# A change to a kernel

A Trainium2 kernel in raw Bass. Each change is traced through the code before it is run; then its result is given, and at the end why.

## The inputs

From the reference program:

~~~python
kernel_name = 'mk_seq_preln_d1_jaxref_r8_e7e0e7'
~~~

The reference program's inputs, by name, type and shape:

~~~text
L0_attn_x: float32 [8, 512, 128]
L0_attn_Wq: float32 [128, 1024]
L0_attn_bq: float32 [1024]
L0_attn_Wkv: float32 [128, 2048]
L0_attn_bkv: float32 [2048]
L0_attn_Wo: float32 [1024, 128]
L0_attn_bo: float32 [128]
L0_ffn_w1s: float32 [128, 512]
L0_ffn_w2s: float32 [128, 512]
L0_ffn_w3s: float32 [512, 128]
L0_ffn_W1: float32 [8, 128, 512]
L0_ffn_W2: float32 [8, 128, 512]
L0_ffn_W3: float32 [8, 512, 128]
L0_ffn_Wg: float32 [128, 8]
~~~

## The kernel

This version passes the check below. Parts that the changes do not touch are left out, as marked.

~~~python
from contextlib import ExitStack
import concourse.bass as bass
from concourse import mybir
F32 = mybir.dt.float32
F32R = mybir.dt.float32r
BF16 = mybir.dt.bfloat16
F16 = mybir.dt.float16
U32 = mybir.dt.uint32
I32 = mybir.dt.int32
ALU = mybir.AluOpType
ACT = mybir.ActivationFunctionType
AX_X = mybir.AxisListType.X
P = 128
BATCH, SEQ, EMB = 8, 512, 128
HEADS, DHEAD = 16, 64
HALF = DHEAD // 2
GROUP = P // HALF
GROUPS = HEADS // GROUP
QT = SEQ // P
UNITS = [[(0, 0), (1, 0), (1, 1)], [(2, k) for k in range(3)], [(3, k) for k in range(4)]]
NU = len(UNITS)
STEPS = GROUP * NU
BSTEPS = GROUPS * STEPS
GW = GROUP * DHEAD
TILES = BATCH * QT
EPS = 1e-5
EXPERTS, INTER = 8, 512
TOKENS = BATCH * SEQ
ROW = EMB + 1
NOBODY = TOKENS
RTILES = TILES + EXPERTS - 1
SLOTS = RTILES * P
CHUNK = INTER // P
RING = 8
AHEAD = 2
NEG = -1e30
X_UP = 2.0 ** 12
V_DOWN = 2.0 ** -16
KA, KB, QA, QB, OT0, OT1, V01, V23, WO, BACK, LNT, LN2, LG = range(13)
SLOT_OF = {QB: 0, OT0: 1, OT1: 2, LG: 3, BACK: 3, V01: 4, V23: 5, LNT: 6, WO: 7, QA: 8, KA: 9, KB: 10, LN2: 11}
FIRST_CHUNKS = 10
def chunks_of(hg, last=False):
    kinds = [OT0, OT1, WO]
    kinds += [] if last and hg == GROUPS - 1 else [QB, V01, V23]
    kinds += [] if last and hg >= GROUPS - 2 else [KA, KB, QA]
    kinds += {1: [BACK, LN2], 2: [LG] if last else [LG, LNT]}.get(hg, [])
    return sorted(kinds, key=lambda k: (SLOT_OF[k], -k))
def chunks_before(hg, kind, last=False):
    return sum(len(chunks_of(i, last)) for i in range(hg)) + chunks_of(hg, last).index(kind)
CHUNKS_PER_BATCH = sum(len(chunks_of(i)) for i in range(GROUPS))
assert CHUNKS_PER_BATCH % 2 == 0
def chunk_at(b, hg, kind, last=False):
    n = chunks_before(hg, kind, last)
    return FIRST_CHUNKS + CHUNKS_PER_BATCH * b + n, (FIRST_CHUNKS + n) % 2
def first_chunk(m):
    return m, m % 2
def end_chunk(i):
    m, bank = chunk_at(BATCH - 1, GROUPS - 1, WO, True)
    return m + 1 + i, (bank + 1 + i) % 2
def attention(nc, ctx, x, wqk, wv, wo, bqk, bv, bo, tables, x_res, xn2, logits, xt2_all, zeros_to, consts):
    def sb(name, shape, dt):
        return ctx.enter_context(nc.sbuf_tensor(name, shape, dt))
    def sem(name):
        return ctx.enter_context(nc.semaphore(name))
    NG = GROUPS
    w_raw = sb("aw_raw", [P, NG * (4 * P + GW)], F32)
    wqk_hi = sb("wqk_hi", [P, NG, 4, P], F16)
    wqk_lo = sb("wqk_lo", [P, NG, 4, P], F16)
# ... lines 69 to 88 left out
    rstd = sb("rstd", [P, QT], F32)
    xn = sb("xn", [P, QT, EMB], F32)
    stats2 = sb("stats2", [P, QT, 6], F32)
    mv2 = sb("mv2", [P, QT, 2], F32)
    veps2 = sb("veps2", [P, QT], F32)
    rstd2 = sb("rstd2", [P, QT], F32)
    xn2_t = sb("xn2_t", [P, QT, EMB], F32)
    xt2 = sb("xt2", [P, SEQ], F32)
    wg_s = sb("wg_s", [P, EXPERTS], F32)
    xt_hi = sb("xt_hi", [P, SEQ], F16)
    xt_lo = sb("xt_lo", [P, SEQ], F16)
    k_half = sb("k_half", [P, 2, SEQ], F32)
    qa_half = sb("qa_half", [P, SEQ], F32)
    prod = sb("prod", [P, 2, 2, 2, SEQ], F32)
    rot = sb("rot", [P, 2, 2, SEQ], F32)
    halves = sb("halves", [P, 2, 4, SEQ], F32R)
    stack = [sb(f"stack{h}", [P, 3, SEQ], F32R) for h in range(GROUP)]
    v_parts = sb("v_parts", [P, 2, 2, QT, GW], F16)
    w_sum = sb("w_sum", [P, 2], F32)
    ones_f = sb("ones_f", [P, P], F32)
# ... lines 109 to 117 left out
    def w_piece(k):
        hi, lo, g0, g1 = w_pieces[k]
        first, wide = (0, 4 * P) if hi is wqk_hi else (NG * 4 * P, GW)
        flat = (lambda t: t[:, g0:g1, :, :].rearrange("p g k m -> p (g k m)")) if hi is wqk_hi else (
            lambda t: t[:, g0:g1, :].rearrange("p g m -> p (g m)"))
        return flat(hi), flat(lo), w_raw[:, first + g0 * wide:first + g1 * wide]
# ... lines 124 to 132 left out
    with ExitStack() as pctx:
        ps_s = pctx.enter_context(nc.psum_tensor("ps_s", [P, 2, 512], F32))
        ps_pt = pctx.enter_context(nc.psum_tensor("ps_pt", [P, 2, 512], F32))
        ps_o = pctx.enter_context(nc.psum_tensor("ps_o", [P, 2, 2, GW], F32))
        ps_m = pctx.enter_context(nc.psum_tensor("ps_m", [P, 2, 512], F32))
# ... lines 138 to 149 left out
        xt_h = sem("xt_h")
        xt_l = sem("xt_l")
        chunk = sem("chunk")
# ... lines 153 to 197 left out
        def tiles_of(u):
            blocks = UNITS[u]
            return [(i, slice(P * min(n for n, b in enumerate(blocks) if b[0] == i),
                              P * (1 + max(n for n, b in enumerate(blocks) if b[0] == i))))
                    for i in sorted({b[0] for b in blocks})]
        def place(j):
            return j % NU, (j % STEPS) // NU, (j // STEPS) % 2
        @block.sync
        def _(sp):
            xr = x.rearrange("b (t p) e -> p (b t) e", p=P)
            sp.dma_start(x_res[:, QT:2 * QT, :], xr[:, 0:QT, :]).then_inc(in_x0, 16)
            sp.dma_start(w_raw[:, 0:4 * NG * P], wqk).then_inc(in_qkv, 16)
            sp.dma_start(w_raw[:, 4 * NG * P:4 * NG * P + NG * GW], wv).then_inc(in_qkv, 16)
            sp.dma_start(ident[:, :], tables["ident"]).then_inc(in_qkv, 16)
            sp.dma_start(bqk_s[:, :, :], bqk).then_inc(in_qkv, 16)
# ... lines 213 to 237 left out
            def save_xn2(b):
                dst = xn2[:, bass.ds(b * QT, QT), 0:EMB] if isinstance(b, int) else xn2_slot(b)
                x_off = b * (P * SEQ) if isinstance(b, int) else sp.snap(b * (P * SEQ))
                sp.wait_ge(ln2, 13 * b + 13)
                sp.dma_start(dst, xn2_t[:, :, :]).then_inc(xn2_saved, 16)
                x_dst = bass.AP(tensor=xt2_all.tensor, offset=x_off, ap=[[SEQ, P], [1, SEQ]])
                sp.wait_ge(xt2d, b + 1)
                sp.dma_start(x_dst, xt2[:, :]).then_inc(xt2_saved, 16)
            def xn2_slot(b):
                full = xn2[:, 0:QT, 0:EMB]
                return bass.AP(tensor=full.tensor, offset=sp.snap(b * (QT * ROW)), ap=[list(a) for a in full.ap])
            def batch(b, last):
                for hg in range(NG - 1 if last else NG):
                    for h in range(GROUP):
                        stack_head(NG * b + hg + 1, h)
                    if hg == 1:
                        save_xn2(b)
# ... lines 255 to 267 left out
        def _(pool):
# ... lines 269 to 277 left out
            def rstd_of(b):
                if 0 < b:
                    pool.wait_ge(ln, 13 * b + 8)
                    nc.gpsimd.tensor_scalar(veps[:, :], mv[:, :, 1], EPS, X_UP ** -2, ALU.add, ALU.mult).then_inc(ln, 1)
                pool.wait_ge(ln, 13 * b + 9)
                nc.gpsimd.tensor_tensor(rstd[:, :], veps[:, :], mhalf[:, :], ALU.pow).then_inc(ln_rstd, 1)
            def rstd2_of(b):
                if b < BATCH:
                    pool.wait_ge(ln2, 13 * b + 8)
                    nc.gpsimd.tensor_scalar(veps2[:, :], mv2[:, :, 1], EPS, 1.0, ALU.add, ALU.mult).then_inc(ln2, 1)
                pool.wait_ge(ln2, 13 * b + 9)
                nc.gpsimd.tensor_tensor(rstd2[:, :], veps2[:, :], mhalf[:, :], ALU.pow).then_inc(ln2_rstd, 1)
            def normalised(out, slot, mv, rstd, ln, ln_rstd, n):
                pool.wait_ge(ln_rstd, n + 1)
                xs = x_res[:, bass.ds(slot * QT, QT), :]
                by_row = lambda a: a.unsqueeze(2).broadcast_to([P, QT, EMB])
                nc.gpsimd.tensor_tensor(out[:, :, :], xs, by_row(mv[:, :, 0]), ALU.subtract).then_inc(ln, 2)
                pool.wait_ge(ln, 13 * n + 11)
                nc.gpsimd.tensor_tensor(out[:, :, :], out[:, :, :], by_row(rstd[:, :]), ALU.mult).then_inc(ln, 2)
            def norm_rows(n):
                rstd_of(n)
                pool.wait_ge(xt_h, n)
                normalised(xn, n + 1, mv, rstd, ln, ln_rstd, n)
            def norm2_rows(b):
                rstd2_of(b)
                pool.wait_ge(xn2_saved, 16 * b + 16)
                pool.wait_ge(xt2_saved, 16 * b + 16)
                normalised(xn2_t, b, mv2, rstd2, ln2, ln2_rstd, b)
            def k_products(G):
                for ab in range(2):
                    pool.wait_ge(kbd, 2 * G + ab + 1)
                    nc.gpsimd.tensor_tensor(prod[:, 0, ab, :, :], k_half[:, ab:ab + 1, :].broadcast_to([P, 2, SEQ]),
                                            rope[:, 0, ab, :, :], ALU.mult).then_inc(kmul, 1)
            def q_first(G):
                pool.wait_ge(qad, G - 1)
                pool.wait_ge(radd, 2 * G)
                nc.gpsimd.tensor_tensor(prod[:, 1, 0, :, :], qa_half[:, :].unsqueeze(1).broadcast_to([P, 2, SEQ]),
                                        rope[:, 1, 0, :, :], ALU.mult).then_inc(qam, 1)
            def rotate(G, kq):
                if kq:
                    pool.wait_ge(qam, G)
                pool.wait_ge(qmul if kq else kmul, G + 3 if kq else 2 * G + 2)
                pool.wait_ge(rlo, 2 * (G - 1) + kq + 1)
                nc.gpsimd.tensor_tensor(rot[:, kq, :, :], prod[:, kq, 0, :, :], prod[:, kq, 1, :, :],
                                        ALU.add).then_inc(radd, 1)
            def k_low(G):
                pool.wait_ge(rhi, 2 * G + 1)
                nc.gpsimd.tensor_tensor(halves[:, :, 3, :], rot[:, 0, :, :], halves[:, :, 0, :].bitcast(F32),
                                        ALU.subtract).then_inc(rlo, 1)
            def q_low(G):
                pool.wait_ge(rhi, 2 * G + 2)
                nc.gpsimd.tensor_tensor(halves[:, :, 2, :], rot[:, 1, :, :], halves[:, :, 1, :].bitcast(F32),
                                        ALU.subtract).then_inc(rlo, 1)
            def group_work(G, norm=None, norm2=None, next_k=True):
                rotate(G, 1)
                k_low(G)
                if norm is not None:
                    norm_rows(norm)
                q_low(G)
                if norm2 is not None:
                    norm2_rows(norm2)
                if next_k:
                    q_first(G + 1)
                    k_products(G + 1)
                    rotate(G + 1, 0)
            def batch(b, last):
                for hg in range(NG):
                    if not (last and hg == NG - 1):
                        group_work(NG * b + hg + 1, b + 1 if hg == 1 and not last else None,
                                   b if hg == 1 else None, not (last and hg == NG - 2))
            rstd_of(0)
            pool.wait_ge(roped, 2)
            k_products(0)
            k_products(1)
            rotate(1, 0)
            for b in range(BATCH):
                batch(b, b == BATCH - 1)
            rstd2_of(BATCH)
        @block.scalar
        def _(act):
            act.sem_inc(expd, 3)
            act.wait_ge(in_qkv, 64)
            squares = rot[:, :, :, :].rearrange("p k h s -> p (k h s)").bitcast(BF16)
            nc.scalar.activation(squares[:, 0:NG * (4 * P + GW)], w_raw[:, :], ACT.Square, accum_out=w_sum[:, 0:1]).then_inc(wsum, 1)
            def w_high(k):
                hi, _, raw = w_piece(k)
                nc.scalar.activation(hi, raw, ACT.Copy, scale=w_up).then_inc(wsplit_hi, 1)
            def xt_high(b, at):
                m, bank = at
                act.wait_ge(chunk, m + 1)
                nc.scalar.copy(xt_hi[:, :], ps_m[:, bank, :]).then_inc(xt_h, 1)
            def xt2_copy(b, at):
                m, bank = at
                act.wait_ge(chunk, m + 1)
                act.wait_ge(xt2_saved, 16 * b + 16)
                nc.scalar.copy(xt2[:, :], ps_m[:, bank, :]).then_inc(xt2d, 1)
            def high(G, kq, first):
                act.wait_ge(radd, 2 * G + kq + 1)
                if not first:
                    for h in range(GROUP):
                        act.wait_ge(stacked[h], 64 * G)
                nc.scalar.copy(halves[:, :, kq, :], rot[:, kq, :, :]).then_inc(rhi, 1)
            def k_bias(G, ab, hg, at, first):
                m, bank = at
                act.wait_ge(chunk, m + 1)
                if not first:
                    act.wait_ge(kmul, 2 * (G - 1) + ab + 1)
                nc.scalar.activation(k_half[:, ab, :], ps_m[:, bank, :], ACT.Identity, bias=bqk_s[:, hg, ab:ab + 1]).then_inc(kbd, 1)
            def q_bias(G, hg, at):
                m, bank = at
                act.wait_ge(chunk, m + 1)
                act.wait_ge(qam, G - 1)
                nc.scalar.activation(qa_half[:, :], ps_m[:, bank, :], ACT.Identity, bias=bqk_s[:, hg, QA:QA + 1]).then_inc(qad, 1)
            def v_first(G, c, par, at, first):
                m, bank = at
                act.wait_ge(chunk, m + 1)
                if not first:
                    act.wait_ge(pvd, STEPS * (G - 1) + 3)
                nc.scalar.activation(v_parts[:, par, 0, 2 * c:2 * c + 2, :].rearrange("p t d -> p (t d)"), ps_m[:, bank, :],
                                     ACT.Copy, scale=V_DOWN).then_inc(v1, 1)
            def exp(n, j):
                u, h, par = place(j)
                act.wait_ge(maxed, n + 1)
                act.wait_ge(turned, n + 1)
                for i, cols in tiles_of(u):
                    last = nc.scalar.activation(probs[u][:, cols], ps_s[:, j % 2, cols], ACT.Exp, bias=negmax[:, par, i, h:h + 1],
                                                accum_out=rowsum[:, par, i, h:h + 1])
                last.then_inc(expd, 1)
            def pt_high(n, j):
                u = j % NU
                act.wait_ge(turned, n + 4)
                act.wait_ge(pvd, n + 1)
                nc.scalar.copy(pt_hi[u][:, :, :].rearrange("p k q -> p (k q)"),
                               ps_pt[:, j % 2, 0:len(UNITS[u]) * P]).then_inc(pthi, 1)
            def ot_copy(c, at):
                m, bank = at
                act.wait_ge(chunk, m + 1)
                nc.scalar.copy(ot_hi[:, :, 2 * c:2 * c + 2, :].rearrange("p f t q -> p f (t q)"),
                               ps_m[:, bank, :].rearrange("p (f q) -> p f q", f=2)).then_inc(otd, 1)
            def batch(b, last):
                for hg in range(NG):
                    tail = last and hg == NG - 1
                    G = NG * b + hg + 1
                    for t in range(STEPS):
                        j = STEPS * hg + t
                        if not (last and j + 2 >= BSTEPS):
                            exp(BSTEPS * b + j + 2, j + 2)
                        if not (last and j + 1 >= BSTEPS):
                            pt_high(BSTEPS * b + j + 1, j + 1)
                        for c in range(2):
                            if t == SLOT_OF[(OT0, OT1)[c]]:
                                ot_copy(c, chunk_at(b, hg, OT0 + c, last))
                        if not tail:
                            for c in range(2):
                                if t == SLOT_OF[(V01, V23)[c]]:
                                    v_first(G, c, (hg + 1) % 2, chunk_at(b, hg, (V01, V23)[c]), False)
                            if t == 2:
                                high(G, 0, False)
                            if t == 4:
                                high(G, 1, False)
                        if t == SLOT_OF[QA] and not (last and hg >= NG - 2):
                            q_bias(G + 1, (hg + 2) % NG, chunk_at(b, hg, QA))
                        for kind in (KA, KB):
                            if t == SLOT_OF[kind] and not (last and hg >= NG - 2):
                                k_bias(G + 1, kind, (hg + 2) % NG, chunk_at(b, hg, kind), False)
                        if hg == 1 and t == SLOT_OF[LN2]:
                            xt2_copy(b, chunk_at(b, hg, LN2))
                        if hg == 2 and not last and t == SLOT_OF[LNT]:
                            xt_high(b + 1, chunk_at(b, hg, LNT))
# ... lines 447 to 478 left out
        def _(dve):
# ... lines 480 to 485 left out
            def ln_stats(slot, n, stats, mv, ln):
                xs = x_res[:, bass.ds(slot * QT, QT), :]
                for t in range(QT):
                    nc.vector.bn_stats(stats[:, t, :], xs[:, t, :]).then_inc(ln, 1)
                dve.wait_ge(ln, 13 * n + 4)
                nc.vector.memset(wait_pad[:, :], 0.0)
                for t in range(QT):
                    nc.vector.bn_aggr(mv[:, t, :], stats[:, t, :]).then_inc(ln, 1)
            def ln_veps(n, mv, veps, ln, shrink):
                dve.wait_ge(ln, 13 * n + 8)
                nc.vector.tensor_scalar(veps[:, :], mv[:, :, 1], EPS, shrink, ALU.add, ALU.mult).then_inc(ln, 1)
            def ln_apply(slot, n, out, mv, rstd, ln, ln_rstd):
                dve.wait_ge(ln_rstd, n + 1)
                xs = x_res[:, bass.ds(slot * QT, QT), :]
                for t in range(QT):
                    nc.vector.tensor_scalar(out[:, t, :], xs[:, t, :], mv[:, t, 0:1], rstd[:, t:t + 1],
                                            ALU.subtract, ALU.mult).then_inc(ln, 1)
            def take_logits(b, at):
                m, bank = at
                dve.wait_ge(chunk, m + 1)
                nc.vector.tensor_copy(logits[:, bass.ds(b * QT, QT), :].rearrange("p t e -> p (t e)"),
                                      ps_m[:, bank, 0:QT * EXPERTS]).then_inc(lgd, 1)
            def xt_low(b, bank):
                dve.wait_ge(xt_h, b + 1)
                nc.vector.tensor_tensor(xt_lo[:, :], ps_m[:, bank, :], xt_hi[:, :], ALU.subtract).then_inc(xt_l, 1)
            def q_products(G, ab, hg, at, first):
                m, bank = at
                dve.wait_ge(chunk, m + 1)
                if not first:
                    dve.wait_ge(radd, 2 * G)
                nc.vector.scalar_tensor_tensor(
                    out=prod[:, 1, ab, :, :], in0=ps_m[:, bank, :].rearrange("p (o s) -> p o s", o=1).broadcast_to([P, 2, SEQ]),
                    scalar=bqk_s[:, hg, QA + ab:QA + ab + 1], in1=rope[:, 1, ab, :, :],
                    op0=ALU.add, op1=ALU.mult).then_inc(qmul, 1)
            def scales(k, norm, done, ready):
                dve.wait_ge(done, 1)
                n = [expo[:, k, i:i + 1] for i in range(6)]
# ... lines 523 to 533 left out
                dve.wait_ge(ready, 6)
                nc.vector.tensor_scalar(down[:, k:k + 1], n[4], 23, None, ALU.logical_shift_left).then_inc(ready, 1)
                nc.vector.tensor_scalar(up[:, k:k + 1], n[5], 23, None, ALU.logical_shift_left).then_inc(ready, 1)
                dve.wait_ge(ready, 8)
            def w_low(k):
                hi, lo, raw = w_piece(k)
                dve.wait_ge(wsplit_hi, k + 1)
                nc.vector.scalar_tensor_tensor(out=lo, in0=raw, scalar=w_up, in1=hi, op0=ALU.mult, op1=ALU.subtract).then_inc(wsplit, 1)
            def v_low(G, c, par, bank):
                dve.wait_ge(v1, 2 * G + c + 1)
                vp = v_parts[:, par, :, 2 * c:2 * c + 2, :].rearrange("p k t d -> p k (t d)")
                nc.vector.scalar_tensor_tensor(out=vp[:, 1, :], in0=ps_m[:, bank, :], scalar=V_DOWN, in1=vp[:, 0, :],
                                               op0=ALU.mult, op1=ALU.subtract).then_inc(v2, 1)
            def rowmax(n, j):
                u, h, par = place(j)
                dve.wait_ge(scored, n + 1)
                for i, cols in tiles_of(u):
                    last = nc.vector.tensor_reduce(negmax[:, par, i, h:h + 1], ps_s[:, j % 2, cols], AX_X, ALU.max, negate=True)
                last.then_inc(maxed, 1)
            def pt_low(n, j):
                u = j % NU
                dve.wait_ge(pthi, n + 1)
                nc.vector.tensor_tensor(pt_lo[u][:, :, :].rearrange("p k q -> p (k q)"), ps_pt[:, j % 2, 0:len(UNITS[u]) * P],
                                        pt_hi[u][:, :, :].rearrange("p k q -> p (k q)"), ALU.subtract).then_inc(ptlo, 1)
            def reciprocals(g, par):
                dve.wait_ge(expd, STEPS * g + STEPS + 3)
                nc.vector.reciprocal(recip[:, :, :], rowsum[:, par, :, :]).then_inc(rec, 1)
                dve.wait_ge(rec, g + 1)
            def normalise(g, c):
                dve.wait_ge(pvd, STEPS * g + (STEPS - NU + 1 if c == 0 else STEPS) + 3)
                nc.vector.tensor_tensor(
                    o_sb[:, 2 * c:2 * c + 2, :].rearrange("p t (h d) -> p (t h) d", d=DHEAD),
                    ps_o[:, c, :, :].rearrange("p t (h d) -> p (t h) d", d=DHEAD),
                    recip[:, 2 * c:2 * c + 2, :].rearrange("p t h -> p (t h)").unsqueeze(2).broadcast_to([P, 2 * GROUP, DHEAD]),
                    ALU.mult).then_inc(normed, 1)
            def ot_low(G, c, at):
                m, bank = at
                dve.wait_ge(otd, 2 * G + c + 1)
                hi = ot_hi[:, :, 2 * c:2 * c + 2, :].rearrange("p f t q -> p f (t q)")
                nc.vector.tensor_tensor(ot_lo[:, :, 2 * c:2 * c + 2, :].rearrange("p f t q -> p f (t q)"),
                                        ps_m[:, bank, :].rearrange("p (f q) -> p f q", f=2), hi, ALU.subtract).then_inc(otl, 1)
            def accumulate(hg, ordinal, at):
                m, bank = at
                dve.wait_ge(chunk, m + 1)
                if hg == 0:
                    nc.vector.tensor_scalar(acc[:, :], ps_m[:, bank, :], bias_col[:, :], None, ALU.add).then_inc(added, 1)
                else:
                    dve.wait_ge(added, ordinal + 1)
                    nc.vector.tensor_tensor(acc[:, :], ps_m[:, bank, :], acc[:, :], ALU.add).then_inc(added, 1)
            def residual(slot, at):
                m, bank = at
                dve.wait_ge(chunk, m + 1)
                xs = x_res[:, bass.ds(slot * QT, QT), :].rearrange("p t e -> p (t e)")
                nc.vector.scalar_tensor_tensor(out=xs, in0=ps_m[:, bank, :], scalar=o_down[:, :], in1=xs, op0=ALU.mult,
                                               op1=ALU.add).then_inc(resd, 1)
            def batch(b, last):
                for hg in range(NG):
                    tail = last and hg == NG - 1
                    g = NG * b + hg
                    for t in range(STEPS):
                        j = STEPS * hg + t
                        if t == STEPS - 1:
                            normalise(g, 0)
                        if t == 0:
                            normalise(g - 1, 1)
                        if not (last and j + 1 >= BSTEPS):
                            pt_low(BSTEPS * b + j + 1, j + 1)
                        if not (last and j + 3 >= BSTEPS):
                            rowmax(BSTEPS * b + j + 3, j + 3)
                        if t == SLOT_OF[QB] and not tail:
                            q_products(g + 1, 1, (hg + 1) % NG, chunk_at(b, hg, QB), False)
                        if not tail:
                            for c in range(2):
                                if t == SLOT_OF[(V01, V23)[c]]:
                                    v_low(g + 1, c, (hg + 1) % 2, chunk_at(b, hg, (V01, V23)[c])[1])
                        for c in range(2):
                            if t == SLOT_OF[OT0 + c]:
                                ot_low(g, c, chunk_at(b, hg, OT0 + c, last))
                        if t == SLOT_OF[WO]:
                            accumulate((hg + NG - 1) % NG, g, chunk_at(b, hg, WO, last))
                        if hg == 1 and t == SLOT_OF[BACK]:
                            residual(b, chunk_at(b, hg, BACK))
                        if t == STEPS - 2:
                            reciprocals(g, hg % 2)
                        if hg == 1:
                            if t == 4:
                                dve.wait_ge(resd, b + 1)
                                nc.vector.memset(wait_pad[:, :], 0.0)
                                ln_stats(b, b, stats2, mv2, ln2)
                        if hg == 2 and t == SLOT_OF[LG]:
                            take_logits(b, chunk_at(b, hg, LG, last))
                        if hg == 0 and t == 3 and not last:
                            ln_stats(b + 2, b + 1, stats, mv, ln)
                        if hg == 2 and not last and t == SLOT_OF[LNT]:
                            xt_low(b + 1, chunk_at(b, hg, LNT)[1])
# ... lines 629 to 632 left out
            scales(0, ps_m[:, 1, 0:1], wnorm, scaling)
            nc.vector.tensor_scalar(rope_down[:, :], w_down, 1.0 / X_UP, None, ALU.mult).then_inc(scaled, 1)
            w_low(0)
            xt_low(0, 0)
# ... lines 637 to 641 left out
            rope_q = rope[:, 1, :, :, :].rearrange("p a h s -> p (a h s)")
            nc.vector.tensor_scalar(rope_q, rope_q, rope_down[:, :], None, ALU.mult).then_inc(roped, 1)
            dve.wait_ge(roped, 2)
            for ab in range(2):
# ... lines 646 to 649 left out
            for kq in range(2):
                dve.wait_ge(qmul if kq else kmul, 2)
                nc.vector.tensor_tensor(rot[:, kq, :, :], prod[:, kq, 0, :, :], prod[:, kq, 1, :, :], ALU.add).then_inc(radd, 1)
            q_products(1, 0, 1, first_chunk(7), False)
            for kq in range(2):
                dve.wait_ge(rhi, kq + 1)
                nc.vector.tensor_tensor(halves[:, :, 2 if kq else 3, :], rot[:, kq, :, :], halves[:, :, kq, :].bitcast(F32),
                                        ALU.subtract).then_inc(rlo, 1)
            dve.wait_ge(in_w, 96)
            for k in range(3, len(w_pieces)):
# ... lines 660 to 668 left out
            nc.vector.scalar_tensor_tensor(out=wo_lo[:, :, :], in0=wo_raw, scalar=wo_up, in1=wo_hi[:, :, :],
                                           op0=ALU.mult, op1=ALU.subtract).then_inc(wol, 1)
            for n in range(3):
                rowmax(n, n)
# ... lines 673 to 688 left out
        def _(pe):
            pe.sem_inc(turned, 3)
            pe.sem_inc(pvd, 3)
            def split3(out, a_hi, a_lo, b_hi, b_lo, start=True, stop=True):
                nc.tensor.matmul(out, a_hi, b_hi, start=start, stop=False)
                nc.tensor.matmul(out, a_hi, b_lo, start=False, stop=False)
                return nc.tensor.matmul(out, a_lo, b_hi, start=False, stop=stop)
            def bank_read(kind, g, hg, b, last):
# ... lines 697 to 704 left out
                if before in (KA, KB):
                    pe.wait_ge(kbd, 2 * (g + 2) + 1 + before - KA)
                elif before == QA:
                    pe.wait_ge(qad, g + 1)
                elif before == QB:
                    pe.wait_ge(qmul, g + 4)
                elif before in (OT0, OT1):
                    pe.wait_ge(otl, 2 * g + 1 + before - OT0)
                elif before in (V01, V23):
                    pe.wait_ge(v2, 2 * (g + 1) + 1 + before - V01)
                elif before == WO:
                    pe.wait_ge(added, g + 2)
                elif before == BACK:
                    pe.wait_ge(resd, b + 1)
                elif before == LNT:
                    pe.wait_ge(xt_l, b + 2)
                elif before == LN2:
                    pe.wait_ge(xt2d, b + 1)
                elif before == LG:
                    pe.wait_ge(lgd, b + 1)
            def project_qk(kind, hg, bank):
                split3(ps_m[:, bank, :], wqk_hi[:, hg, kind, :], wqk_lo[:, hg, kind, :], xt_hi[:, :], xt_lo[:, :]).then_inc(chunk, 1)
            def project_v(c, hg, bank):
                for u in range(2):
                    t = 2 * c + u
                    last = split3(ps_m[:, bank, u * GW:(u + 1) * GW], xt_hi[:, t * P:(t + 1) * P], xt_lo[:, t * P:(t + 1) * P],
                                  wv_hi[:, hg, :], wv_lo[:, hg, :])
                last.then_inc(chunk, 1)
            def project(kind, hg, bank):
                if kind <= QB:
                    project_qk(kind, hg, bank)
                else:
                    project_v(0 if kind == V01 else 1, hg, bank)
            def turn_x(b, xn, ln, bank):
                pe.wait_ge(ln, 13 * b + 13)
                for t in range(QT):
                    last = nc.tensor.transpose(ps_m[:, bank, t * P:(t + 1) * P], xn[:, t, :], ident[:, :])
                last.then_inc(chunk, 1)
            def router(b, bank):
                pe.wait_ge(xt2d, b + 1)
                for t in range(QT):
                    last = nc.tensor.matmul(ps_m[:, bank, t * EXPERTS:(t + 1) * EXPERTS], xt2[:, t * P:(t + 1) * P], wg_s[:, :],
                                            start=True, stop=True)
                last.then_inc(chunk, 1)
            def turn_o(c, n_norm, bank):
                pe.wait_ge(normed, n_norm)
                for u in range(2):
                    for f in range(2):
                        k = 2 * f + u
                        last = nc.tensor.transpose(ps_m[:, bank, k * P:(k + 1) * P], o_sb[:, 2 * c + u, f * P:(f + 1) * P], ident[:, :])
                last.then_inc(chunk, 1)
            def out_project(hg, f, bank):
                w = 2 * hg + f
                return split3(ps_m[:, bank, :], wo_hi[:, w, :], wo_lo[:, w, :], ot_hi[:, f, :, :].rearrange("p t q -> p (t q)"),
                              ot_lo[:, f, :, :].rearrange("p t q -> p (t q)"), start=(f == 0), stop=(f == 1))
            def turn_back(bank):
                for t in range(QT):
                    last = nc.tensor.transpose(ps_m[:, bank, t * P:(t + 1) * P], acc[:, t * P:(t + 1) * P], ident[:, :])
                last.then_inc(chunk, 1)
            def scores(n, j, g):
                u, h, _ = place(j)
# ... lines 766 to 778 left out
            def turn_p(n, j):
                u = j % NU
                pe.wait_ge(expd, n + 4)
                pe.wait_ge(ptlo, n + 1)
                for k in range(len(UNITS[u])):
                    last = nc.tensor.transpose(ps_pt[:, j % 2, k * P:(k + 1) * P], probs[u][:, k * P:(k + 1) * P], ident[:, :])
                last.then_inc(turned, 1)
# ... lines 786 to 795 left out
                        for v in parts:
                            last = nc.tensor.matmul(out, pt[:, blk, :], v_parts[:, par, v, k, h * DHEAD:(h + 1) * DHEAD],
                                                    start=(k == 0 and pt is pt_hi[u] and v == 0),
                                                    stop=(k == i and pt is pt_lo[u]))
                last.then_inc(pvd, 1)
            def issue(kind, g, hg, b, bank):
                if kind in (KA, KB, QA):
                    if hg == 2:
                        pe.wait_ge(xt_l, b + 2)
                    project(kind, (hg + 2) % NG, bank)
                elif kind in (QB, V01, V23):
                    project(kind, (hg + 1) % NG, bank)
                elif kind in (OT0, OT1):
                    turn_o(kind - OT0, 2 * g + kind - OT0 + 1, bank)
                elif kind == BACK:
                    pe.wait_ge(added, g + 1)
                    turn_back(bank)
                elif kind == LNT:
                    turn_x(b + 1, xn, ln, bank)
                elif kind == LN2:
                    turn_x(b, xn2_t, ln2, bank)
                elif kind == LG:
                    router(b, bank)
            def batch(b, last):
                for hg in range(NG):
                    g = NG * b + hg
                    for t in range(STEPS):
                        j = STEPS * hg + t
                        n = BSTEPS * b + j
                        if not (last and j + 1 >= BSTEPS):
                            turn_p(n + 1, j + 1)
                        if not (last and j + 3 >= BSTEPS):
                            scores(n + 3, j + 3, g + (t + 3) // STEPS)
                        wo_bank = chunk_at(b, hg, WO, last)[1]
                        if t == SLOT_OF[WO]:
                            out_project((hg + NG - 1) % NG, 1, wo_bank).then_inc(chunk, 1)
                        for kind in chunks_of(hg, last):
                            if t == SLOT_OF[kind] and kind != WO:
                                bank_read(kind, g, hg, b, last)
                                issue(kind, g, hg, b, chunk_at(b, hg, kind, last)[1])
                        if t == SLOT_OF[WO] - 1:
                            bank_read(WO, g, hg, b, last)
                            pe.wait_ge(otl, 2 * g + 2)
                            out_project((hg + NG - 1) % NG, 0, wo_bank)
                        values(n, j, g)
# ... lines 841 to 843 left out
            pe.wait_ge(wsum, 1)
            nc.tensor.matmul(ps_m[:, 1, 0:1], ones_f[:, :], w_sum[:, 0:1], start=True, stop=True).then_inc(wnorm, 1)
            pe.wait_ge(wsplit, 1)
            pe.wait_ge(xt_l, 1)
            project(KA, 0, 1)
            for m, (kind, hg, read, value) in enumerate((
# ... lines 850 to 877 left out
            out_project(NG - 1, 0, end_chunk(2)[1])
            out_project(NG - 1, 1, end_chunk(2)[1]).then_inc(chunk, 1)
            pe.wait_ge(added, ends + 2)
            turn_back(end_chunk(3)[1])
# ... lines 882 to 884 left out
def mixture(nc, ctx, x_res, xn2, logits, xt2_all, routed, base, w_shared, w_experts, consts, out):
    def sb(name, shape, dt):
        return ctx.enter_context(nc.sbuf_tensor(name, shape, dt))
    def sem(name):
        return ctx.enter_context(nc.semaphore(name))
    E, T = EXPERTS, TILES
    WALL = 3 * INTER
    PIECE = INTER // 2
# ... lines 893 to 914 left out
    xt_hi = sb("fxt_hi", [P, 2, SEQ], F32R)
    xt_lo = sb("fxt_lo", [P, 2, SEQ], F32R)
# ... lines 917 to 926 left out
    ps_h = ctx.enter_context(nc.psum_tensor("ps_h", [P, 2, 2, 512], F32))
    ps_x = ctx.enter_context(nc.psum_tensor("ps_x", [P, 512], F32))
    ps_t = ctx.enter_context(nc.psum_tensor("ps_t", [P, 512], F32))
    ps_y = ctx.enter_context(nc.psum_tensor("ps_y", [P, 2, 512], F32))
# ... lines 931 to 972 left out
    PAIRS = BATCH // 2
    FIRST_ROWS = 3
    TURNS = -(-RTILES // RING)
    LAST = RTILES - RING * (TURNS - 1)
    @block.sync
    def _(sp):
# ... lines 979 to 983 left out
        def first_rows():
            sp.wait_ge(spread, 16 * T)
            for v in range(FIRST_ROWS):
                sp.dma_start(rows[:, v, :], routed[v * P:(v + 1) * P, :]).then_inc(rin[v], 16)
# ... lines 988 to 1021 left out
        for v in range(RING):
            sp.wait_ge(outd[v], 16 * (TURNS if v < LAST else TURNS - 1))
    @block.gpsimd
    def _(pool):
        nc.gpsimd.memset(yt[:, 1, :], 0.0).then_inc(zero, 1)
        pool.wait_ge(slotted, 2)
        for b in range(BATCH):
            for t in range(QT * b, QT * (b + 1)):
                nc.gpsimd.indirect_dma_start(
                    out=routed, out_offset=bass.IndirectOffsetOnAxis(ap=slot_u[:, t:t + 1], axis=0),
                    in_=xn2[:, QT + t, :], in_offset=None).then_inc(spread, 16)
            pool.wait_ge(whi, b + 1)
            for first in range(0, WALL, PIECE):
# ... lines 1035 to 1038 left out
        def gather(k, v):
            pool.wait_ge(rin[v], 16 * k + 16)
            nc.gpsimd.indirect_dma_start(
                out=res[:, v, :], out_offset=None, in_=base,
                in_offset=bass.IndirectOffsetOnAxis(ap=rows[:, v, EMB:ROW].bitcast(U32), axis=0),
                bounds_check=bound, oob_is_err=False).then_inc(gin[v], 16)
        def scatter(k, v):
            pool.wait_ge(ra, RING * k + v + 3)
            nc.gpsimd.indirect_dma_start(
                out=out, out_offset=bass.IndirectOffsetOnAxis(ap=rows[:, v, EMB:ROW].bitcast(U32), axis=0),
                in_=res[:, v, :], in_offset=None, bounds_check=bound, oob_is_err=False).then_inc(outd[v], 16)
# ... lines 1050 to 1055 left out
        def turn(k, last):
            for v in range(LAST if last else RING):
                if v + AHEAD < (LAST if last else RING):
                    gather(k, v + AHEAD)
                elif not last:
                    gather(k + 1, v + AHEAD - RING)
                scatter(k, v)
# ... lines 1063 to 1069 left out
        def x_high(k, v):
            act.wait_ge(in_x[v], 16 * k + 16)
            nc.scalar.copy(xt_hi[:, v, :], xt_raw[:, v, :]).then_inc(sxh, 1)
        def gelu(s, p):
            act.wait_ge(sh, s + 1)
            act.wait_ge(shm, s + 1)
            nc.scalar.activation(gate[:, p, :], ps_h[:, p, 0, :], ACT.Gelu).then_inc(sg, 1)
        def h_high(s, p):
            act.wait_ge(shm, s + 3)
            act.wait_ge(syc, s + 1)
            nc.scalar.copy(ht_hi[:, p, :], hid[:, p, :]).then_inc(shh, 1)
        def w_high(k, v):
            act.wait_ge(in_w[v], 16 * k + 16)
            e = 2 * k + v
            nc.scalar.copy(we_hi[:, bass.ds(e, 1), :].rearrange("p o w -> p (o w)"), w_raw[:, v, :]).then_inc(whi, 1)
        def y_copy(b, v):
            act.wait_ge(syc, CHUNK * b + CHUNK + 2)
            act.wait_ge(syt, b + 1)
            nc.scalar.copy(yt[:, v, :], ps_y[:, v, :]).then_inc(sye, 1)
# ... lines 1089 to 1108 left out
        def row_high(j, v):
            act.wait_ge(rxt, j + 1)
            nc.scalar.copy(rxt_hi[:, v % 2, :], ps_x[:, 0:P]).then_inc(rxh, 1)
        def row_gelu(j, v):
            act.wait_ge(rh, j + 1)
            act.wait_ge(rhm, j + 1)
            nc.scalar.activation(gate[:, v % 2, :], ps_h[:, v % 2, 0, :], ACT.Gelu).then_inc(rg, 1)
        def turned_high(j, v):
            act.wait_ge(rht, j + 1)
            nc.scalar.copy(ht_hi[:, v % 2, :], ps_t[:, :]).then_inc(rhh, 1)
        def turn(k, last):
            for v in range(LAST if last else RING):
                j = RING * k + v
                if not (last and v + 3 >= LAST):
                    row_high(j + 3, v + 3)
                if not (last and v + 2 >= LAST):
                    row_gelu(j + 2, v)
                if not (last and v + 1 >= LAST):
                    turned_high(j + 1, v + 1)
# ... lines 1128 to 1135 left out
    def _(dve):
# ... lines 1137 to 1142 left out
        V = nc.vector
        def x_low(b, v):
            dve.wait_ge(sxh, b + 1)
            V.tensor_tensor(xt_lo[:, v, :], xt_raw[:, v, :], xt_hi[:, v, :].bitcast(F32), ALU.subtract).then_inc(sxl, 1)
        steps = [0]
        def link(ins):
            steps[0] += 1
            ins.then_inc(rt, 1)
            dve.wait_ge(rt, steps[0])
# ... lines 1152 to 1194 left out
        def multiply(s, p):
            dve.wait_ge(sg, s + 1)
            V.tensor_tensor(hid[:, p, :], ps_h[:, p, 1, :], gate[:, p, :], ALU.mult).then_inc(shm, 1)
        def h_low(s, p):
            dve.wait_ge(shh, s + 1)
            V.tensor_tensor(ht_lo[:, p, :], hid[:, p, :], ht_hi[:, p, :].bitcast(F32), ALU.subtract).then_inc(shl, 1)
        def add_shared(b):
            dve.wait_ge(syt, b + 3)
            xs = x_res[:, bass.ds((b + 1) * QT, QT), :].rearrange("p t e -> p (t e)")
            V.tensor_tensor(xs, ps_t[:, :], xs, ALU.add).then_inc(sr, 1)
# ... lines 1205 to 1224 left out
        def row_low(j, v):
            dve.wait_ge(rxh, j + 1)
            V.tensor_tensor(rxt_lo[:, v % 2, :], ps_x[:, 0:P], rxt_hi[:, v % 2, :].bitcast(F32), ALU.subtract).then_inc(rxl, 1)
        def row_multiply(j, v):
            dve.wait_ge(rg, j + 1)
            V.tensor_tensor(hid[:, v % 2, :], ps_h[:, v % 2, 1, :], gate[:, v % 2, :], ALU.mult).then_inc(rhm, 1)
        def turned_low(j, v):
            dve.wait_ge(rhh, j + 1)
            V.tensor_tensor(ht_lo[:, v % 2, :], ps_t[:, :], ht_hi[:, v % 2, :].bitcast(F32), ALU.subtract).then_inc(rhl, 1)
        def add_rows(j, k, v):
            dve.wait_ge(ry, j + 1)
            dve.wait_ge(gin[v], 16 * k + 16)
            V.tensor_tensor(res[:, v, :], ps_y[:, v % 2, 0:EMB], res[:, v, :], ALU.add).then_inc(rp, 1)
            dve.wait_ge(rp, j + 1)
            V.tensor_tensor(res[:, v, :], ps_y[:, v % 2, EMB:2 * EMB], res[:, v, :], ALU.add).then_inc(ra, 1)
        def turn(k, last):
            for v in range(LAST if last else RING):
                j = RING * k + v
                if not (last and v + 3 >= LAST):
                    row_low(j + 3, v + 3)
                if not (last and v + 2 >= LAST):
                    row_multiply(j + 2, v)
                if not (last and v + 1 >= LAST):
                    turned_low(j + 1, v + 1)
                add_rows(j, k, v)
# ... lines 1250 to 1260 left out
        def split3(o, a_hi, a_lo, b_hi, b_lo, start, stop, skip=False):
            nc.tensor.matmul(o, a_hi, b_hi, start=start, stop=False, skip_group_check=skip)
            nc.tensor.matmul(o, a_hi, b_lo, start=False, stop=False, skip_group_check=skip)
            return nc.tensor.matmul(o, a_lo, b_hi, start=False, stop=stop, skip_group_check=skip)
# ... lines 1265 to 1268 left out
        def hidden(s, v, c):
            pe.wait_ge(shm, s + 1)
            for w in range(2):
                cols = slice(w * INTER + c * P, w * INTER + (c + 1) * P)
                last = split3(ps_h[:, c % 2, w, :], ws_hi[:, cols], ws_lo[:, cols], xt_hi[:, v, :], xt_lo[:, v, :], True, True)
            last.then_inc(sh, 1)
        def project(s, b, v, c):
            if c == 0:
                pe.wait_ge(sye, b + 1)
            pe.wait_ge(shl, s + 1)
            w3 = slice(2 * INTER + c * EMB, 2 * INTER + (c + 1) * EMB)
            split3(ps_y[:, v, :], ws_hi[:, w3], ws_lo[:, w3], ht_hi[:, c % 2, :], ht_lo[:, c % 2, :],
                   c == 0, c == CHUNK - 1).then_inc(syc, 1)
        def turn_y(b, v):
            pe.wait_ge(sye, b + 3)
            pe.wait_ge(sr, b + 2)
            for i in range(QT):
                last = nc.tensor.transpose(ps_t[:, i * P:(i + 1) * P], yt[:, v, i * P:(i + 1) * P], ident[:, :])
            last.then_inc(syt, 1)
# ... lines 1288 to 1310 left out
        def expert(j):
            return pe.value_load(owner[0:1, bass.ds(j, 1)], min_val=0, max_val=E - 1)
        def weights(w, e, first, width):
            return w[:, bass.ds(e, 1), first:first + width].rearrange("p o w -> p (o w)")
        def turn_rows(j, k, v):
            pe.wait_ge(rin[v % RING], 16 * k + 16)
            pe.wait_ge(rxl, j + 1)
            nc.tensor.transpose(ps_x[:, 0:P], rows[:, v % RING, 0:EMB], ident[:, :]).then_inc(rxt, 1)
        def row_hidden(j, v, e):
            pe.wait_ge(rxl, j + 2)
            pe.wait_ge(rhm, j + 1)
            for w in range(2):
                last = split3(ps_h[:, v % 2, w, :], rxt_hi[:, v % 2, :], rxt_lo[:, v % 2, :],
                              weights(we_hi, e, w * INTER, INTER), weights(we_lo, e, w * INTER, INTER), True, True)
            last.then_inc(rh, 1)
        def turn_hidden(j, v):
            pe.wait_ge(rhm, j + 3)
            pe.wait_ge(rhl, j + 1)
            for c in range(CHUNK):
                last = nc.tensor.transpose(ps_t[:, c * P:(c + 1) * P], hid[:, v % 2, c * P:(c + 1) * P], ident[:, :])
            last.then_inc(rht, 1)
        def row_project(j, v, e):
            pe.wait_ge(rhl, j + 2)
            pe.wait_ge(ra, j + 1)
            for c in range(CHUNK):
                cols = slice(c * P, (c + 1) * P)
                w3 = slice(2 * INTER + c * EMB, 2 * INTER + (c + 1) * EMB)
                both = we[:, :, bass.ds(e, 1), w3].rearrange("p s o w -> p s (o w)")
                nc.tensor.matmul(ps_y[:, v % 2, 0:2 * EMB].rearrange("p (s w) -> p s w", s=2), ht_hi[:, v % 2, cols], both,
                                 start=(c == 0), stop=False)
                last = nc.tensor.matmul(ps_y[:, v % 2, 0:EMB], ht_lo[:, v % 2, cols],
                                        weights(we_hi, e, 2 * INTER + c * EMB, EMB), start=False, stop=(c == CHUNK - 1))
            last.then_inc(ry, 1)
# ... lines 1344 to 1368 left out
def build(nc, t, out):
    dram = lambda name, shape: nc.dram_tensor(name, shape, F32, kind="Internal").ap()
# ... lines 1371 to 1373 left out
    with ExitStack() as ctx:
        sb = lambda name, shape, dt: ctx.enter_context(nc.sbuf_tensor(name, shape, dt))
# ... lines 1376 to 1387 left out
def kernel(**inputs):
# ... lines 1389 to 1393 left out
    D, H = DHEAD, HEADS
    def halves(w):
        w = w.reshape(w.shape[0], GROUPS, GROUP, 2, HALF)
        return w.transpose(0, 1, 3, 2, 4).reshape(w.shape[0], GROUPS, 2, P)
# ... lines 1398 to 1402 left out
    cos, sin = (np.tile(f(ang).astype(np.float32).T, (GROUP, 1)) for f in (np.cos, np.sin))
# ... lines 1404 to 1414 left out
    def expert(w1, w2, w3):
        lead = w1.shape[:-2]
        w3 = np.moveaxis(w3.reshape(*lead, CHUNK, P, EMB), -3, -2).reshape(*lead, P, CHUNK * EMB)
        return np.concatenate([w1, w2, w3], axis=-1)
    arrays.update({
# ... lines 1420 to 1422 left out
        "rev": np.tile(np.arange(EXPERTS, 0, -1, dtype=np.float32), (P, 1)),
        "tile_no": np.tile(np.arange(RTILES, dtype=np.float32), (P, 1)),
# ... lines 1425 to 1428 left out
    t = {k: nc.dram_tensor(k + "_dram", v.shape, _mybir.dt.from_np(v.dtype), kind="ExternalInput").ap() for k, v in arrays.items()}
    out = nc.dram_tensor("out_dram", a["L0_attn_x"].shape, F32, kind="ExternalOutput").ap()
# ... lines 1431 to 1434 left out
~~~

## The check

Each version is built for the chip and then run in the instruction-level simulator with its race detector on. The run must end, and the outputs must be finite and agree with the reference within bounds. A version can fail by a data race, a semaphore race, a deadlock, NaN or inf, wrong values, a read of memory that it has not written, or a refusal by the build. The simulator fills memory that was never written with NaN and refuses most reads of bytes that still belong to an earlier tile.

## Change 1, to the kernel above

~~~diff
--- before.py
+++ after.py
@@ -37,7 +37,7 @@
 X_UP = 2.0 ** 12
 V_DOWN = 2.0 ** -16
 KA, KB, QA, QB, OT0, OT1, V01, V23, WO, BACK, LNT, LN2, LG = range(13)
-SLOT_OF = {QB: 0, OT0: 1, OT1: 2, LG: 3, BACK: 3, V01: 4, V23: 5, LNT: 6, WO: 7, QA: 8, KA: 9, KB: 10, LN2: 11}
+SLOT_OF = {QB: 0, OT0: 1, OT1: 2, LNT: 3, BACK: 3, QA: 4, KA: 5, KB: 6, WO: 8, V01: 9, V23: 10, LN2: 11, LG: 11}
 FIRST_CHUNKS = 10
 def chunks_of(hg, last=False):
     kinds = [OT0, OT1, WO]
@@ -95,8 +95,8 @@
     xn2_t = sb("xn2_t", [P, QT, EMB], F32)
     xt2 = sb("xt2", [P, SEQ], F32)
     wg_s = sb("wg_s", [P, EXPERTS], F32)
-    xt_hi = sb("xt_hi", [P, SEQ], F16)
-    xt_lo = sb("xt_lo", [P, SEQ], F16)
+    xt_hi = sb("xt_hi", [P, 2, SEQ], F16)
+    xt_lo = sb("xt_lo", [P, 2, SEQ], F16)
     k_half = sb("k_half", [P, 2, SEQ], F32)
     qa_half = sb("qa_half", [P, SEQ], F32)
     prod = sb("prod", [P, 2, 2, 2, SEQ], F32)
@@ -329,21 +329,22 @@
                 nc.gpsimd.tensor_tensor(halves[:, :, 2, :], rot[:, 1, :, :], halves[:, :, 1, :].bitcast(F32),
                                         ALU.subtract).then_inc(rlo, 1)
             def group_work(G, norm=None, norm2=None, next_k=True):
+                k_low(G)
                 rotate(G, 1)
-                k_low(G)
-                if norm is not None:
-                    norm_rows(norm)
                 q_low(G)
+                if next_k:
+                    q_first(G + 1)
                 if norm2 is not None:
                     norm2_rows(norm2)
                 if next_k:
-                    q_first(G + 1)
                     k_products(G + 1)
                     rotate(G + 1, 0)
+                if norm is not None:
+                    norm_rows(norm)
             def batch(b, last):
                 for hg in range(NG):
                     if not (last and hg == NG - 1):
-                        group_work(NG * b + hg + 1, b + 1 if hg == 1 and not last else None,
+                        group_work(NG * b + hg + 1, b + 1 if hg == 0 and not last else None,
                                    b if hg == 1 else None, not (last and hg == NG - 2))
             rstd_of(0)
             pool.wait_ge(roped, 2)
@@ -365,7 +366,7 @@
             def xt_high(b, at):
                 m, bank = at
                 act.wait_ge(chunk, m + 1)
-                nc.scalar.copy(xt_hi[:, :], ps_m[:, bank, :]).then_inc(xt_h, 1)
+                nc.scalar.copy(xt_hi[:, b % 2, :], ps_m[:, bank, :]).then_inc(xt_h, 1)
             def xt2_copy(b, at):
                 m, bank = at
                 act.wait_ge(chunk, m + 1)
@@ -431,9 +432,9 @@
                             for c in range(2):
                                 if t == SLOT_OF[(V01, V23)[c]]:
                                     v_first(G, c, (hg + 1) % 2, chunk_at(b, hg, (V01, V23)[c]), False)
-                            if t == 2:
+                            if t == 0:
                                 high(G, 0, False)
-                            if t == 4:
+                            if t == 3:
                                 high(G, 1, False)
                         if t == SLOT_OF[QA] and not (last and hg >= NG - 2):
                             q_bias(G + 1, (hg + 2) % NG, chunk_at(b, hg, QA))
@@ -507,7 +508,7 @@
                                       ps_m[:, bank, 0:QT * EXPERTS]).then_inc(lgd, 1)
             def xt_low(b, bank):
                 dve.wait_ge(xt_h, b + 1)
-                nc.vector.tensor_tensor(xt_lo[:, :], ps_m[:, bank, :], xt_hi[:, :], ALU.subtract).then_inc(xt_l, 1)
+                nc.vector.tensor_tensor(xt_lo[:, b % 2, :], ps_m[:, bank, :], xt_hi[:, b % 2, :], ALU.subtract).then_inc(xt_l, 1)
             def q_products(G, ab, hg, at, first):
                 m, bank = at
                 dve.wait_ge(chunk, m + 1)
@@ -594,12 +595,12 @@
                         j = STEPS * hg + t
                         if t == STEPS - 1:
                             normalise(g, 0)
+                        if not (last and j + 3 >= BSTEPS):
+                            rowmax(BSTEPS * b + j + 3, j + 3)
                         if t == 0:
                             normalise(g - 1, 1)
                         if not (last and j + 1 >= BSTEPS):
                             pt_low(BSTEPS * b + j + 1, j + 1)
-                        if not (last and j + 3 >= BSTEPS):
-                            rowmax(BSTEPS * b + j + 3, j + 3)
                         if t == SLOT_OF[QB] and not tail:
                             q_products(g + 1, 1, (hg + 1) % NG, chunk_at(b, hg, QB), False)
                         if not tail:
@@ -722,19 +723,20 @@
                     pe.wait_ge(xt2d, b + 1)
                 elif before == LG:
                     pe.wait_ge(lgd, b + 1)
-            def project_qk(kind, hg, bank):
-                split3(ps_m[:, bank, :], wqk_hi[:, hg, kind, :], wqk_lo[:, hg, kind, :], xt_hi[:, :], xt_lo[:, :]).then_inc(chunk, 1)
-            def project_v(c, hg, bank):
+            def project_qk(kind, hg, bank, x):
+                split3(ps_m[:, bank, :], wqk_hi[:, hg, kind, :], wqk_lo[:, hg, kind, :], xt_hi[:, x, :], xt_lo[:, x, :]).then_inc(chunk, 1)
+            def project_v(c, hg, bank, x):
                 for u in range(2):
                     t = 2 * c + u
-                    last = split3(ps_m[:, bank, u * GW:(u + 1) * GW], xt_hi[:, t * P:(t + 1) * P], xt_lo[:, t * P:(t + 1) * P],
+                    last = split3(ps_m[:, bank, u * GW:(u + 1) * GW], xt_hi[:, x, t * P:(t + 1) * P], xt_lo[:, x, t * P:(t + 1) * P],
                                   wv_hi[:, hg, :], wv_lo[:, hg, :])
                 last.then_inc(chunk, 1)
-            def project(kind, hg, bank):
+            def project(kind, G, bank):
+                hg, x = G % NG, G // NG % 2
                 if kind <= QB:
-                    project_qk(kind, hg, bank)
+                    project_qk(kind, hg, bank, x)
                 else:
-                    project_v(0 if kind == V01 else 1, hg, bank)
+                    project_v(0 if kind == V01 else 1, hg, bank, x)
             def turn_x(b, xn, ln, bank):
                 pe.wait_ge(ln, 13 * b + 13)
                 for t in range(QT):
@@ -802,9 +804,9 @@
                 if kind in (KA, KB, QA):
                     if hg == 2:
                         pe.wait_ge(xt_l, b + 2)
-                    project(kind, (hg + 2) % NG, bank)
+                    project(kind, g + 2, bank)
                 elif kind in (QB, V01, V23):
-                    project(kind, (hg + 1) % NG, bank)
+                    project(kind, g + 1, bank)
                 elif kind in (OT0, OT1):
                     turn_o(kind - OT0, 2 * g + kind - OT0 + 1, bank)
                 elif kind == BACK:
~~~

### Trace

**Step 1. The hunks.**
1. `SLOT_OF`: chunk kinds get new slots; this sets issue order and the `ps_m` bank of every chunk.
2. `xt_hi`, `xt_lo`: [P, 2, SEQ] F16, 2 KiB more per partition in all.
3. Pool `group_work`: `k_low` goes before `rotate(G, 1)`, `q_first` before `norm2_rows`, `norm_rows` goes last; `norm` is asked at hg 0 instead of 1. Semaphores rlo, radd, qam, ln.
4. `xt_high` writes `xt_hi[:, b % 2, :]`.
5. `high` moves to t 0 and t 3.
6. `xt_low` writes half b % 2.
7. DVE: `rowmax` goes before `normalise(g - 1, 1)` and `pt_low`.
8. `project*` take an absolute group G and the half `G // NG % 2`.
9. `issue` passes g + 2 and g + 1.

**Step 2. Chunk order and banks.** HALF 32, GROUP 4, NG 4, STEPS 12. New orders: hg 0 and 3: QB OT0 OT1 QA KA KB WO V01 V23 (9). hg 1: QB OT0 OT1 BACK QA KA KB WO V01 V23 LN2 (11). hg 2: QB OT0 OT1 LNT QA KA KB WO V01 V23 LG (11). The sum is 40, even, so the assert holds. No two kinds of one hg share a slot, so issue order on PE equals list order; WO alone opens a step early, at t 7, when KB at 6 is already issued. The last batch: hg 2 is QB OT0 OT1 WO V01 V23 LG and hg 3 is OT0 OT1 WO, WO still last, which `end_chunk` needs.

**Step 3. Are banks freed?** Each chunk waits for the reader of the chunk two back. In `bank_read` the printed thresholds include V01: `2 * (g + 1) + 1`, LG: `b + 1`, LN2: `b + 1`, QA: `g + 1`. `q_bias(G + 1)` at g leaves qad at g + 1 (`q_first(2)` asks qad 1), which agrees. The lines that find `before` and step g back across a group are left out. One crossing deserves a look: for g 0 the chunk two back lies in the prologue. Formerly hg 3 ended in KA, KB; now it ends in V01, V23. If the hidden lines simply take the previous hg, QB at chunk 10 waits for v2 at 1 instead of kbd at 3. `first_chunk(7)` feeds the group-1 QA product, so chunks 8 and 9 are probably KA and KB of group 1, read by `k_bias` on ACT. Before that QB, PE runs `turn_p(1)`, with `pe.wait_ge(expd, n + 4)`, value 5, of which 3 are seeded: exp 0 and 1 are over. ScalarE is a strict FIFO, as the Trainium skill states, so if the prologue puts those biases ahead of the exps the bank is free. That prologue is left out, so this remains a small doubt.

**Step 4. Is `xt` doubled consistently?** Batch 0: `xt_low(0, 0)` and the prologue's `project(KA, 0, 1)` use half 0; prologue groups 0 and 1 give `G // 4 % 2` = 0. b 0, hg 2: LNT at t 3 fills half 1 (`xt_high(1)`). QA, KA, KB at t 4 to 6 use g + 2 = 4, half 1, after `pe.wait_ge(xt_l, b + 2)`. V01, V23 at t 9, 10 use g + 1 = 3, half 0, still batch 0. With one buffer these would read batch 1; the second half is what permits the move. hg 3: QB and V use group 4, half 1. Reuse: `xt_high(2)` writes half 0 at b 1 hg 2; the last reader of half 0 was V23 at b 0 hg 2. `act.wait_ge(chunk, m + 1)` on the LNT chunk is later on PE, whose matmuls complete in program order by the Trainium skill. `xt_low` follows through xt_h. Closed.

**Step 5. Is b a Python number there?** Pool prints `for b in range(BATCH)`. `save_xn2` has a branch for a b that is not int on SP. The loops of ACT, DVE and PE are left out. This stays a doubt without a finding.

**Step 6. Pool counts.** G 1 at g 0: `k_low(1)` waits rhi 3, from `high(1, 0)` at t 0, which waits radd 3, given by the prologue's `rotate(1, 0)` after two DVE adds. `rotate(1, 1)`: rlo at least 2, qmul 4 (prologue 3 plus QB at t 0). It writes `rot[1]`, whose last readers are the group-0 subtraction; closed by `rlo, 2 * (G - 1) + kq + 1`. `high(1, 1)` at t 3 waits radd 4; then `q_low`. `q_first(2)`: qad 1 (QA at t 4), radd 4. `k_products(2)`: kbd 5, 6 (t 5, 6); its overwrite of `prod[0]` comes after `rotate(1, 0)`, covered by the radd 4 wait. `rotate(2, 0)`: rlo 3, so `k_low(1)` has read `rot[0]`. Middle trip G 6: rhi 13, radd 14, rlo 12, same pattern. Last: group_work(31) without next_k: `k_low`, `rotate`, `q_low` only.

**Step 7. Does early `high` deadlock?** At t 0 of g, `high(G, 0)` waits `stacked[h], 64 * G`: copies of group G - 1 = g. Head 3 of that stack is free once scores of group g - 1 end, issued by PE at its t 8. Halves for it were finished from `high` at t 0 and 3 of g - 1. At hg 3, SP has `save_xn2` ahead of the group's copies; it waits xt2d, which ACT gives at hg 1 t 11. That is earlier than the wait. No cycle. Overwriting `halves` is covered by the same stacked wait.

**Step 8. Moved norms.** At hg 0, `norm_rows(b + 1)` needs ln at 13(b + 1) + 8 from `ln_stats(b + 2, b + 1)` on DVE at hg 0 t 3, and xt_h at b + 1 from the previous hg 2. Both are available. Its output reaches LNT at hg 2 through ln 13(b + 1) + 13. Does the next `ln_stats` overwrite `mv` under Pool? DVE's `xt_low(b + 1)` at hg 2 follows xt_h, hence `turn_x`, hence Pool's last ln increment. Closed. `norm2_rows(b)` at hg 1 needs resd-driven statistics at t 4; BACK is at 3, and added g + 1 comes from hg 0's WO. LN2 at t 11 waits for it; nothing in it waits on LN2 of the same batch.

**Step 9. DVE order.** At t, `rowmax(n + 3)` needs `scores(n + 3)`, behind `turn_p(n + 1)` on PE, which needs exp(n + 1) (ACT t - 1) and an older `pt_low`. PE's chunk waits up to t - 1 need DVE readers from t - 1 or before, already issued. `pt_low(n + 1)` serves values one step later. `normalise(g - 1, 1)` at t 0 still precedes OT1. `scores` and `values` are partly left out, so their exact waits cannot be counted. No cycle in the printed ones.

**Step 10. V, WO and LG late.** `v_first(G)` at t 9 waits pvd 12g + 3, past since t 0. Values of g + 1 start after t 10. WO's first half at t 7 waits otl 2g + 2 from t 1, 2. `router` at hg 2 t 11 reads `xt2` before the next hg 1 rewrites it; that ACT copy waits for a later chunk.

**Step 11. Forecast.** Nothing printed fails. The riskiest access is the V projection after LNT at hg 2, closed by `hg, x = G % NG, G // NG % 2`. Remaining doubt is the prologue crossing of step 3 (a race) and the hidden loops of step 5. A pass is forecast.

Verdict before the run: it passes the check (chance of passing: 77 in 100).

### Result

The version deadlocked.

~~~text
DeadlockException: Deadlock detected!
simulate(): machine quiescent with 11 timeline(s) still parked — deadlock:
  Core 0: ACT waits for PE, PE waits for ACT.
  Core 0: ACT is stuck at I-4876 (EventSemaphore, just before kernel.py:397): chunk (Sem114) is 316 and must be >= 319. PE I-17617 (Matmult, kernel.py:748) would add 1, but comes 11 instructions after I-17604, where PE is stuck; 9 more instructions would add to it.
  Core 0: PE is stuck at I-17604 (EventSemaphore, just before kernel.py:786): expd (Sem148) is 375 and must be >= 376. ACT I-4881 (Activation, kernel.py:404) would add 1, but comes 4 instructions after I-4876, where ACT is stuck; 11 more instructions would add to it.
  Core 0: DVE is stuck at I-7533 (TensorScalarPtr, kernel.py:546): v1 (Sem144) is 62 and must be >= 63. ACT I-4877 (Activation, kernel.py:397) would add 1, but comes 1 instruction after I-4876, where ACT is stuck; 1 more instruction would add to it.
  Core 0: SP is stuck at I-775 (DMACopy, kernel.py:242): ln2 (Sem117) is 104 and must be >= 117. DVE I-7620 (BNStats, kernel.
~~~

## Trying a fix

ACT waits for `chunk` 319 and sees 316. ACT's line in `v_first` wants m = 318 = 10 + 40 * 7 + 28: batch 7, hg 2, V01 at index 8 of the ordinary list. The last batch drops LNT, QA, KA, KB there, so PE issues V01 at index 4, m = 314, and V23 as 315: 316 chunks exist. The call `chunk_at(b, hg, (V01, V23)[c])` omits `last`. Formerly V01 and V23 preceded those four kinds; the new `SLOT_OF` puts them behind. PE's `turn_p` needs `expd` 376, while ACT, in program order, cannot reach that `exp`. DVE's `v1` 63 is G 31. SP's line is cut. A repair can count the last batch's own list; `v_low` has the same omission, harmless only because four chunks preserve bank parity.

~~~diff
--- before.py
+++ after.py
@@ -432,5 +432,5 @@
                             for c in range(2):
                                 if t == SLOT_OF[(V01, V23)[c]]:
-                                    v_first(G, c, (hg + 1) % 2, chunk_at(b, hg, (V01, V23)[c]), False)
+                                    v_first(G, c, (hg + 1) % 2, chunk_at(b, hg, (V01, V23)[c], last), False)
                             if t == 0:
                                 high(G, 0, False)
@@ -607,5 +607,5 @@
                             for c in range(2):
                                 if t == SLOT_OF[(V01, V23)[c]]:
-                                    v_low(g + 1, c, (hg + 1) % 2, chunk_at(b, hg, (V01, V23)[c])[1])
+                                    v_low(g + 1, c, (hg + 1) % 2, chunk_at(b, hg, (V01, V23)[c], last)[1])
                         for c in range(2):
                             if t == SLOT_OF[OT0 + c]:
~~~

With `last` passed, ACT waits for 315 and 316, both already reached, so `exp` follows and `turn_p` can run. Banks stay the same, and hg 0 and 1 have equal lists. Other calls without `last` concern QB, always first, or kinds absent from hg 2 and 3 of the last batch. The remaining risk is the ending, where LG now follows V23 and the waits between those chunks are partly left out. Chance of passing: 86 in 100.

The patched version passed the check.

The run confirms the cause, and that nothing in the last batch or the ending fails behind it in the simulator; the patched version was not run on a chip. The patch cures the fault: ACT now waits for the chunk that PE issues. It adds no ordering and gives up no part of the change. The `v_low` hunk changes no value, since both lists give the same bank, so the pass proves nothing about it.

## Why change 1 failed

The count that a consumer waits for must cover its own chunk, and PE must be able to reach it without that consumer's later work. `chunks_before` counts whatever list its `last` argument selects, so a call without `last` gives PE's number only where both lists hold the same number of chunks ahead of that kind. Before the change V01 had index 4 and V23 index 5 at hg 2 in both lists, because every dropped kind stood behind them, so the missing argument did nothing. A chip would hang too (not run): the Trainium skill's page on debugging hangs lists unsatisfiable semaphore waits as a cause.

The trace in hindsight. Step 10's sentence is true but stops short: "`v_first(G)` at t 9 waits pvd 12g + 3, past since t 0." It checked that wait and skipped the one above it, `act.wait_ge(chunk, m + 1)`. Step 2 had written out both chunk orders for hg 2, with V01 fifth in the last batch and ninth otherwise, but never compared them with the arguments that the consumers pass. PE's loop prints `chunk_at(b, hg, kind, last)`; the V consumers print `chunk_at(b, hg, (V01, V23)[c])`.

Step 9's "No cycle in the printed ones" and step 11's "Nothing printed fails" are false for the same reason. Step 9 took the chunk waits as needing only earlier readers and did not run the last batch. The doubts of steps 3 and 5 were not the cause: the patched version passed the check with those lines unaltered.

To carry over. When a change reorders a schedule whose rounds do not all hold the same entries, recompute each consumer's index in every kind of round and compare it with the producer's. A call that omits a flag such as `last` is harmless only while what the consumer takes from it, the chunk number or only the bank, agrees with the producer's.
